# A change to a kernel

A Trainium2 kernel in raw Bass for eight cores. Each change is traced through the code before it is run; then its result is given, and at the end why.

## The inputs

From the reference program:

~~~python
kernel_name = 'mk_prb_d1_jaxref_2048_f94d7a'
def setup_inputs(seed: int = 0):
    np.random.seed(seed)
    _w = jnp.asarray
    def _L0_attn_setup():
        import jax, jax.numpy as jnp
        import numpy as np
        import math
        EMBED_DIM = 2048
        NUM_HEADS = 16
        HEAD_DIM = EMBED_DIM // NUM_HEADS
        ROPE_BASE = 10000.0
        def apply_rope(x):
            B, S, H, D = x.shape
            half = D // 2
            positions = jnp.arange(S, dtype=x.dtype)
            inv_freq = 1.0 / ROPE_BASE ** (jnp.arange(0, D, 2, dtype=x.dtype) / D)
            angles = positions[:, None] * inv_freq[None, :]
            sin = jnp.sin(angles)[None, :, None, :]
            cos = jnp.cos(angles)[None, :, None, :]
            x1, x2 = (x[..., :half], x[..., half:])
            return jnp.concatenate([x1 * cos - x2 * sin, x1 * sin + x2 * cos], axis=-1)
        key = jax.random.key(seed)
        ks = jax.random.split(key, 5)
        B, S, E = (2, 2048, EMBED_DIM)
        scale = 1.0 / math.sqrt(E)
        return {'x': jax.random.normal(ks[0], (B, S, E), dtype=jnp.float32), 'wq': jax.random.normal(ks[1], (E, E), dtype=jnp.float32) * scale, 'wk': jax.random.normal(ks[2], (E, E), dtype=jnp.float32) * scale, 'wv': jax.random.normal(ks[3], (E, E), dtype=jnp.float32) * scale, 'wo': jax.random.normal(ks[4], (E, E), dtype=jnp.float32) * scale}
    _L0_attn_in = _L0_attn_setup()
    def _L0_ffn_setup():
        import jax, jax.numpy as jnp
        import numpy as np
        B, S, D_IN, D_OUT = (4, 2048, 2048, 2048)
        EPS = 1e-10
        key = jax.random.key(seed)
        kx, kw, kb = jax.random.split(key, 3)
        x = jax.random.normal(kx, (B, S, D_IN), dtype=jnp.float32)
        weight = jax.random.normal(kw, (D_OUT, D_IN), dtype=jnp.float32) * 0.02
        bias = jax.random.normal(kb, (D_OUT,), dtype=jnp.float32) * 0.02
        return {'x': x, 'weight': weight, 'bias': bias}
    _L0_ffn_in = _L0_ffn_setup()
    _d = {
        "L0_attn_x": _L0_attn_in["x"],
        "L0_attn_wq": _L0_attn_in["wq"],
        "L0_attn_wk": _L0_attn_in["wk"],
        "L0_attn_wv": _L0_attn_in["wv"],
        "L0_attn_wo": _L0_attn_in["wo"],
        "L0_ffn_weight": _L0_ffn_in["weight"],
        "L0_ffn_bias": _L0_ffn_in["bias"],
    }
    _x0 = _d["L0_attn_x"]
    _d["L0_attn_x"] = jax.random.normal(jax.random.fold_in(jax.random.key(seed), 1), (8, 2048, 2048), dtype=_x0.dtype)
    del _x0
    return _d
~~~

## The kernel

This version passes the check below.

~~~python
import math
import numpy as np
import ml_dtypes
import concourse.bass as bass
import concourse.mybir as mybir
from concourse.bass_utils import run_bass_kernel_spmd
from contextlib import ExitStack
F32 = mybir.dt.float32
BF16 = mybir.dt.bfloat16
AF = mybir.ActivationFunctionType
ALU = mybir.AluOpType
AX = mybir.AxisListType
BF = ml_dtypes.bfloat16
E = 2048
S = 2048
H = 16
D = 128
NT = 16
CH = 4
NP = H // 2
INV_SQRT_D = 1.0 / math.sqrt(128.0)
LN_EPS = 1e-5
FFN_EPS = 1e-10
def make_ring():
    ring = []
    due = []
    for h in range(H):
        for c in range(CH):
            items = [("pair", h, c, j) for j in range(2 * c)]
            items += [("AB", h, c, 0), ("C", h, c, 0)]
            for it in items:
                ring.append(it)
                due = [(n - 1, x) for n, x in due]
                while due and due[0][0] == 0:
                    ring.append(due.pop(0)[1])
                if it[0] == "C":
                    due.append((3, ("RS", h, c, 0)))
    ring += [x for _, x in due]
    return ring
NET = 8
RING = make_ring()
R = len(RING)
IS_EXP = [k != "RS" for k, _, _, _ in RING]
EXP_OF = [sum(IS_EXP[:r]) for r in range(R)]
RING_OF_EXP = [r for r in range(R) if IS_EXP[r]]
NEXP = len(RING_OF_EXP)
POS = {RING[r]: r for r in range(R)}
FIRST_R = [min(r for r in range(R) if RING[r][1] == h) for h in range(H)]
def ring_pos(kind, h, c, j=0):
    return POS[(kind, h, c, j)]
MASK_DONE = {}
n_ = 0
for r_ in range(R):
    if RING[r_][0] == "AB":
        n_ += 2
        MASK_DONE[r_] = n_
    if RING[r_][0] == "C":
        n_ += 1
        MASK_DONE[r_] = n_
ADD_DONE = {}
FOLD_DONE = {}
DIAG_DONE = {}
n_ = 0
nd_ = 0
for r_ in range(R):
    k_, h_, c_, j_ = RING[r_]
    if k_ == "pair":
        if j_ == 0:
            ADD_DONE[r_] = n_ + 1
        else:
            n_ += 1
            ADD_DONE[r_] = n_
        if j_ == 2 * c_ - 1:
            n_ += 1
            FOLD_DONE[4 * h_ + c_] = n_
    if k_ == "AB" and c_:
        nd_ += 1
        DIAG_DONE[4 * h_ + c_] = nd_
UNITS = []
for c_ in range(CH):
    UNITS += [("K", 0, c_), ("Q", 0, c_), ("K", 1, c_), ("Q", 1, c_), ("V", 0, 2 * c_), ("V", 0, 2 * c_ + 1)]
NSTART = len(UNITS)
for g_ in range(1, NP):
    UNITS += [("V", g_, u) for u in range(8)]
    for h_ in (2 * g_, 2 * g_ + 1):
        UNITS += [("K", h_, c) for c in range(CH)] + [("Q", h_, c) for c in range(CH)]
QS_AT = NSTART + 24 * 3
UNITS.insert(QS_AT, ("QS", 0, 0))
NPROJ = len(UNITS)
UNITS += [("F", 0, m) for m in range(NT)]
UNIT_OF = {u: i for i, u in enumerate(UNITS)}
ROPES = [i for i, u in enumerate(UNITS) if u[0] in "KQ" and u[0] != "QS"]
ROPE_OF = {u: q for q, u in enumerate(ROPES)}
def last_unit_of_pair(kind, g):
    return max(i for i, u in enumerate(UNITS) if u[0] == kind and (u[1] == g if kind == "V" else u[1] // 2 == g))
FILL = [[] for _ in range(R)]
for g_ in range(NP):
    lo_ = FIRST_R[2 * g_]
    hi_ = FIRST_R[2 * g_ + 2] if g_ + 1 < NP else R
    if g_ + 1 < NP:
        first_ = min(i for i, u in enumerate(UNITS) if u[0] == "V" and u[1] == g_ + 1)
        units_ = list(range(first_, first_ + 24))
        if QS_AT == first_ - 1:
            units_ = [QS_AT] + units_
    else:
        lo_ += 8
        units_ = list(range(NPROJ, NPROJ + NT))
    steps_ = [(u, s) for u in units_ for s in range(1 if UNITS[u][0] == "QS" else 16)]
    n_it_ = hi_ - lo_
    for i_ in range(n_it_):
        a_ = len(steps_) * i_ // n_it_
        b_ = len(steps_) * (i_ + 1) // n_it_
        FILL[lo_ + i_] = steps_[a_:b_]
ENDS = [[u for u, s in f if s == (0 if UNITS[u][0] == "QS" else 15)] for f in FILL]
START = [("T", 0), ("T", 1), ("T", 2), ("T", 3)]
for c_ in range(CH):
    u_ = 6 * c_
    START += [("U", u_), ("U", u_ + 1)]
    for k_ in range(4):
        if c_ < 3:
            START.append(("T", 4 * c_ + 4 + k_))
        START.append(("U", u_ + 2 + k_))
NS = len(START)
def start_tile(k):
    return START[k][1] if 0 <= k < NS and START[k][0] == "T" else None
NQ = 32
QA_AT = {4 + 4 * k: k for k in range(NQ)}
QB_AT = {FIRST_R[6] + 26 + 5 * k: k for k in range(NQ)}
assert max(QA_AT) < FIRST_R[6] and max(QB_AT) < FIRST_R[14] - 8
P2_CB = [1, 1, 1, 1, 2, 2, 2, 2, 3, 3, 3, 3, 0, 0, 0, 0]
F_BUF = {0: 0, 1: 2, 2: 0, 3: 1}
O_BUF = {0: 2, 1: 1, 2: 2, 3: 0}
def build_nc():
    nc = bass.Bass("TRN2", target_bir_lowering=False)
    x_d = nc.dram_tensor("x", [S, E], F32, kind="ExternalInput").ap()
    wq_d = nc.dram_tensor("wq", [E, E], F32, kind="ExternalInput").ap()
    wk_d = nc.dram_tensor("wk", [E, E], F32, kind="ExternalInput").ap()
    wv_d = nc.dram_tensor("wv", [E, E], F32, kind="ExternalInput").ap()
    wo_d = nc.dram_tensor("wo", [E, E], F32, kind="ExternalInput").ap()
    wf_d = nc.dram_tensor("wf", [E, E], F32, kind="ExternalInput").ap()
    bias_d = nc.dram_tensor("fbias", [1, E], F32, kind="ExternalInput").ap()
    tab_d = nc.dram_tensor("tab", [128, 2 * S], F32, kind="ExternalInput").ap()
    tri_d = nc.dram_tensor("tri", [128, 128], BF16, kind="ExternalInput").ap()
    one_d = nc.dram_tensor("one", [128, 128], BF16, kind="ExternalInput").ap()
    idn_d = nc.dram_tensor("idn", [128, 128], BF16, kind="ExternalInput").ap()
    onf_d = nc.dram_tensor("onf", [128, 128], F32, kind="ExternalInput").ap()
    y_d = nc.dram_tensor("y", [S, E], F32, kind="ExternalOutput").ap()
    outT_d = nc.dram_tensor("outT_scr", [H, 128, S], BF16, kind="Internal").ap()
    wtT_d = nc.dram_tensor("wtT_scr", [NT, 128, E], BF16, kind="Internal").ap()
    yp_d = nc.dram_tensor("yp_scr", [NT, 128, 512], F32, kind="Internal").ap()
    ctx = ExitStack()
    def area(names_shapes):
        st = ExitStack()
        return st, [st.enter_context(nc.sbuf_tensor(n, s, d)) for n, s, d in names_shapes]
    with ctx:
        keep = lambda st: ctx.push(st.pop_all())
        st, (xnT, tri, one, idn, onf, epsv, bias3, accw, accr, scl, thr, nthr) = area([
            ("xnT", [128, NT * S], BF16), ("tri_s", [128, 128], BF16), ("one_s", [128, 128], BF16),
            ("idn_s", [128, 128], BF16), ("onf_s", [128, 128], F32), ("epsv", [128, 1], F32),
            ("bias3", [128, 1], F32), ("accw", [128, NQ], F32), ("accr", [128, 1], F32),
            ("scl", [128, 1], F32), ("thr", [128, 1], F32), ("nthr", [128, 1], F32)])
        keep(st)
        st, t = area([(f"mv{i}", [128, 2], F32) for i in range(4)] + [(f"rstd{i}", [128, 1], F32) for i in range(4)]
                     + [(f"nb{i}", [128, 1], F32) for i in range(4)] + [(f"st6{i}", [128, 24], F32) for i in range(2)])
        mv, rstd, nb, st6 = t[0:4], t[4:8], t[8:12], t[12:14]
        keep(st)
        st, (wk, wq, wv, v0) = area([("wk_s", [128, NT * 256], BF16), ("wq_s", [128, NT * 256], BF16),
                                     ("wv_s", [128, NT * 256], BF16), ("v0", [128, NT * 256], BF16)])
        st.close()
        st, (wb0, wb2) = area([("wb0", [128, NT * 512], BF16), ("wb2", [128, NT * 512], BF16)])
        keep(st)
        st, (tab,) = area([("tab_s", [128, 2 * S], F32)])
        st.close()
        st, (wb1,) = area([("wb1", [128, NT * 512], BF16)])
        keep(st)
        WB = [wb0, wb1, wb2]
        st, t = area([(f"{n}{i}", [128, S], BF16) for i in (1, 0, 2) for n in ("kT", "qT")] + [("v1", [128, NT * 256], BF16)])
        kT = [t[2], t[0], t[4]]
        qT = [t[3], t[1], t[5]]
        V = [v0, t[6]]
        st.close()
        st, OT = area([(f"ot{i}", [128, S], BF16) for i in range(8)])
        keep(st)
        st, t = area([(f"rr{i}", [128, 1024], BF16) for i in range(3)] + [(f"tt{i}", [128, 1024], BF16) for i in range(2)])
        RR, TT = t[0:3], t[3:5]
        st.close()
        st, t = area([("ot8", [128, S], BF16), ("ot9", [128, S], BF16), ("bs0", [128, 512], F32)])
        OT += t[0:2]
        bs0 = t[2]
        keep(st)
        st, t = area([(f"xst{i}", [128, E], F32) for i in range(4)] + [(f"xnn{i}", [128, E], BF16) for i in range(2)])
        XS, XN = t[0:4], t[4:6]
        st.close()
        att = ([(f"et{i}", [128, 1024], BF16) for i in range(NET)] + [("acc", [128, 1024], F32)]
               + [(f"accf{i}", [128, 512], BF16) for i in range(2)] + [(f"accd{i}", [128, 384], BF16) for i in range(2)]
               + [("lnr", [128, 512], F32)] + [(f"inv{i}", [128, 512], F32) for i in range(2)]
               + [(f"oT{i}", [128, S], BF16) for i in range(2)]
               + [(f"wst{i}", [128, 1024], F32) for i in range(2)] + [(f"qt{i}", [128, 1024], BF16) for i in range(2)]
               + [("wtT", [128, 1024], BF16)])
        st, t = area(att)
        ET, t = t[0:NET], t[NET:]
        acc, ACCF, ACCD, lnr, INV, oT, WST, QT, wtT = t[0], t[1:3], t[3:5], t[5], t[6:8], t[8:10], t[10:12], t[12:14], t[14]
        st.close()
        st, t = area([(f"ot{10 + i}", [128, S], BF16) for i in range(4)]
                     + [("bs1", [128, 512], F32), ("padb", [128, 7680 // 2 + (NET - 6) * 1024], BF16)]
                     + [(f"poT{i}", [128, S], BF16) for i in range(2)]
                     + [(f"xa{i}", [128, 512], F32) for i in range(4)] + [(f"ob{i}", [128, 512], F32) for i in range(3)])
        OT += t[0:4]
        BS, XA, OB = [bs0, t[4]], t[8:12], t[12:15]
        keep(st)
        pst = ExitStack()
        TP = [pst.enter_context(nc.psum_tensor(f"tp{i}", [128, 1024], BF16)) for i in range(4)]
        pst.close()
        SC = [ctx.enter_context(nc.psum_tensor(f"sc{i}", [128, 1024], F32)) for i in range(2)]
        PJ = [ctx.enter_context(nc.psum_tensor(f"pj{i}", [128, 512], F32)) for i in range(2)]
        PV = [ctx.enter_context(nc.psum_tensor(f"pv{i}", [128, 512], F32)) for i in range(2)]
        BANKS = [SC[0][:, 0:512], SC[0][:, 512:1024], SC[1][:, 0:512], SC[1][:, 512:1024],
                 PJ[0][:, :], PJ[1][:, :], PV[0][:, :], PV[1][:, :]]
        sem = lambda n: ctx.enter_context(nc.semaphore(n))
        pS, pP, pU, pT, p2F, p2O = [sem(n) for n in ("pS", "pP", "pU", "pT", "p2F", "p2O")]
        aE, aI, aU, aT, aR, aN, aQ = [sem(n) for n in ("aE", "aI", "aU", "aT", "aR", "aN", "aQ")]
        vM, vA, vD, vC, vX, vR, vN = [sem(n) for n in ("vM", "vA", "vD", "vC", "vX", "vR", "vN")]
        v0s, vSt, vAg, vNb, vT, vQs, vTh, vQ, v2 = [sem(n) for n in ("v0s", "vSt", "vAg", "vNb", "vT", "vQs", "vTh", "vQ", "v2")]
        gB = sem("gB")
        dX = [sem(f"dX{i}") for i in range(4)]
        dC, dTab = sem("dC"), sem("dTab")
        dWk, dWq, dWv = sem("dWk"), sem("dWq"), sem("dWv")
        dSo = [sem("dSo0"), sem("dSo1")]
        dWf = [sem("dWf0"), sem("dWf1")]
        dTw, dSw = sem("dTw"), sem("dSw")
        dWB = [sem(f"dWB{i}") for i in range(3)]
        dWO = [sem(f"dWO{i}") for i in range(3)]
        dXa = [sem(f"dXa{i}") for i in range(4)]
        dOb = [sem(f"dOb{i}") for i in range(3)]
        dOT = sem("dOT")
        dBs = [sem("dBs0"), sem("dBs1")]
        NCONST = 4 * 16
        def cols(t, off, n, width):
            return bass.AP(t, off, [[width, 128], [1, n]])
        with nc.Block("main") as block:
            @block.tensor
            def _(e):
                def transpose_tile(t):
                    if t == 0:
                        e.wait_ge(dC, NCONST)
                    e.wait_ge(aN, t + 1)
                    for hf in range(2):
                        if t >= 2:
                            e.wait_ge(aT if hf == 0 else vT, t - 1)
                        for b in range(8):
                            mm = e.transpose(TP[(2 * t + hf) % 4][:, b * 128:(b + 1) * 128],
                                             XN[t % 2][:, (8 * hf + b) * 128:(8 * hf + b + 1) * 128], idn[:, :])
                        mm.then_inc(pT, 1)
                def unit_step(u, s):
                    kind, a, c = UNITS[u]
                    bank = PJ[u % 2]
                    if s == 0:
                        if u >= 2 and u < NPROJ + 2:
                            e.wait_ge(aU, u - 1)
                        elif u >= 2:
                            e.wait_ge(v2, u - 1 - NPROJ)
                    if kind == "QS":
                        e.wait_ge(vQs, 1)
                        e.matmul(bank[:, 0:1], onf[:, :], accr[:, :], start=True, stop=True).then_inc(pU, 1)
                        return
                    if kind == "F":
                        if u == NPROJ and s == 0:
                            e.wait_ge(dWB[0], 16)
                        mm = e.matmul(bank[:, :], cols(xnT, s * S + c * 128, 128, NT * S),
                                      cols(WB[0], s * 512, 512, NT * 512), start=(s == 0), stop=(s == 15))
                    elif kind == "V":
                        if s == 0:
                            e.wait_ge(dWv, 16 * (a + 1))
                            if u < NSTART:
                                e.wait_ge(aT, 2 * c + 2)
                                e.wait_ge(vT, 2 * c + 2)
                        for k in (2 * s, 2 * s + 1):
                            tile, eb = 2 * c + k // 16, k % 16
                            mm = e.matmul(bank[:, (k // 16) * 256:(k // 16 + 1) * 256],
                                          cols(xnT, eb * S + tile * 128, 128, NT * S),
                                          cols(wv, eb * 256, 256, NT * 256), start=(eb == 0), stop=(eb == 15))
                    else:
                        if s == 0:
                            e.wait_ge(dWk if kind == "K" else dWq, 16 * (a // 2 + 1))
                            if u < NSTART:
                                e.wait_ge(aT, 4 * c + 4)
                                e.wait_ge(vT, 4 * c + 4)
                        w = wk if kind == "K" else wq
                        mm = e.matmul(bank[:, :], cols(w, s * 256 + (a % 2) * 128, 128, NT * 256),
                                      cols(xnT, s * S + c * 512, 512, NT * S), start=(s == 0), stop=(s == 15))
                    if s == 15:
                        mm.then_inc(pU, 1)
                def scores(r):
                    kind, h, c, j = RING[r]
                    sc = SC[r % 2]
                    if r >= 2:
                        e.wait_ge(aE, r - 1)
                    if kind == "RS":
                        ci = 4 * h + c
                        rab = ring_pos("AB", h, c)
                        ab = ET[EXP_OF[rab] % NET]
                        cc = ET[EXP_OF[ring_pos("C", h, c)] % NET]
                        e.wait_ge(vM, MASK_DONE[ring_pos("C", h, c)])
                        if c:
                            e.wait_ge(vA, FOLD_DONE[ci])
                            e.wait_ge(vD, DIAG_DONE[ci])
                            e.matmul(sc[:, 0:512], one[:, :], ACCF[ci % 2][:, :], start=True, stop=False)
                            e.matmul(sc[:, 128:512], one[:, :], ACCD[ci % 2][:, :], start=False, stop=False)
                            e.matmul(sc[:, 0:128], one[:, :], ab[:, 0:128], start=False, stop=False)
                        else:
                            e.matmul(sc[:, 0:512], one[:, :], ab[:, 0:512], start=True, stop=False)
                            e.matmul(sc[:, 128:512], one[:, :], ab[:, 512:896], start=False, stop=False)
                        e.matmul(sc[:, 384:512], one[:, :], ab[:, 896:1024], start=False, stop=False)
                        e.matmul(sc[:, 256:512], one[:, :], cc[:, 0:256], start=False, stop=True).then_inc(pS, 1)
                        return
                    k_, q_ = kT[h % 3], qT[h % 3]
                    e.wait_ge(vR, ROPE_OF[UNIT_OF[("Q", h, c)]] + 1)
                    kt = lambda i: k_[:, i * 128:(i + 1) * 128]
                    q0 = c * 512
                    if kind == "pair":
                        e.matmul(sc[:, 0:512], kt(2 * j), q_[:, q0:q0 + 512], start=True, stop=True)
                        e.matmul(sc[:, 512:1024], kt(2 * j + 1), q_[:, q0:q0 + 512], start=True, stop=True).then_inc(pS, 1)
                    elif kind == "AB":
                        e.matmul(sc[:, 0:512], kt(4 * c), q_[:, q0:q0 + 512], start=True, stop=True)
                        e.matmul(sc[:, 512:896], kt(4 * c + 1), q_[:, q0 + 128:q0 + 512], start=True, stop=True)
                        e.matmul(sc[:, 896:1024], kt(4 * c + 3), q_[:, q0 + 384:q0 + 512], start=True, stop=True).then_inc(pS, 1)
                    else:
                        e.matmul(sc[:, 0:256], kt(4 * c + 2), q_[:, q0 + 256:q0 + 512], start=True, stop=True).then_inc(pS, 1)
                def values(r):
                    kind, h, c, j = RING[r]
                    ci = 4 * h + c
                    pv = PV[ci % 2]
                    et = ET[EXP_OF[r] % NET]
                    first = kind == "pair" and j == 0 or kind == "AB" and c == 0
                    if first:
                        if ci >= 2:
                            e.wait_ge(vN, ci - 1)
                        e.wait_ge(aU, last_unit_of_pair("V", h // 2) + 1)
                    e.wait_ge(aE, r + 1)
                    if kind in ("AB", "C"):
                        e.wait_ge(vM, MASK_DONE[r])
                    v = lambda i: cols(V[(h // 2) % 2], i * 256 + (h % 2) * 128, 128, NT * 256)
                    if kind == "pair":
                        e.matmul(pv[:, :], v(2 * j), et[:, 0:512], start=first, stop=False)
                        e.matmul(pv[:, :], v(2 * j + 1), et[:, 512:1024], start=False, stop=False).then_inc(pP, 1)
                    elif kind == "AB":
                        e.matmul(pv[:, :], v(4 * c), et[:, 0:512], start=first, stop=False)
                        e.matmul(pv[:, 128:512], v(4 * c + 1), et[:, 512:896], start=False, stop=False)
                        e.matmul(pv[:, 384:512], v(4 * c + 3), et[:, 896:1024], start=False, stop=False).then_inc(pP, 1)
                    else:
                        e.matmul(pv[:, 256:512], v(4 * c + 2), et[:, 0:256], start=False, stop=True).then_inc(pP, 1)
                for ev, x in START:
                    if ev == "T":
                        transpose_tile(x)
                    else:
                        for s in range(16):
                            unit_step(x, s)
                scores(0)
                scores(1)
                for i in range(R):
                    if i + 2 < R:
                        scores(i + 2)
                    if i and IS_EXP[i - 1]:
                        values(i - 1)
                    for u, s in FILL[i]:
                        unit_step(u, s)
                def ffn_group(n):
                    cb = P2_CB[n]
                    if n % 4 == 0:
                        e.wait_ge(dWB[F_BUF[cb]], {1: 16, 2: 32, 3: 16}[cb])
                    for t in range(4):
                        b = (n % 2) * 4 + t
                        tt = (n % 4) * 4 + t
                        if n == 0:
                            e.wait_ge(aE, R)
                        elif n == 1:
                            if t < 2:
                                e.wait_ge(v2, NT)
                            else:
                                e.wait_ge(vN, 4 * H)
                        else:
                            e.wait_ge(v2, NT + 4 * (n - 2) + t + 1)
                        for s in range(16):
                            mm = e.matmul(BANKS[b], cols(xnT, s * S + tt * 128, 128, NT * S),
                                          cols(WB[F_BUF[cb]], s * 512, 512, NT * 512), start=(s == 0), stop=False)
                    mm.then_inc(p2F, 1)
                def out_group(n):
                    cb = P2_CB[n]
                    if n == 0:
                        e.wait_ge(dOT, 14 * 16)
                    if n % 4 == 0:
                        e.wait_ge(dWO[O_BUF[cb]], {1: 16, 2: 16, 3: 16, 0: 32}[cb])
                    for t in range(4):
                        b = (n % 2) * 4 + t
                        tt = (n % 4) * 4 + t
                        if cb == 0:
                            e.wait_ge(v2, NT + 4 * (n - 2) + t + 1)
                        for hh in range(H):
                            src = OT[hh] if hh < 14 else oT[hh % 2]
                            mm = e.matmul(BANKS[b], src[:, tt * 128:(tt + 1) * 128],
                                          cols(WB[O_BUF[cb]], hh * 512, 512, NT * 512),
                                          start=(cb == 0 and hh == 0), stop=(hh == H - 1))
                        mm.then_inc(p2O, 1)
                ffn_group(0)
                for n in range(1, 12):
                    ffn_group(n)
                    out_group(n - 1)
                for n in range(11, 16):
                    out_group(n)
            @block.scalar
            def _(e):
                def rstd_of(t):
                    e.wait_ge(vAg, t + 1)
                    if t == 0:
                        e.wait_ge(v0s, 2)
                    if t >= 4:
                        e.wait_ge(aN, t - 3)
                    e.activation(out=rstd[t % 4][:, :], in_=mv[t % 4][:, 1:2], func=AF.Ln,
                                 bias=epsv[:, :]).then_inc(aR, 1)
                    e.wait_ge(aR, 2 * t + 1)
                    e.activation(out=rstd[t % 4][:, :], in_=rstd[t % 4][:, :], func=AF.Exp,
                                 scale=-0.5).then_inc(aR, 1)
                def normalize(t):
                    e.wait_ge(vNb, t + 1)
                    e.wait_ge(aR, 2 * t + 2)
                    if t >= 2:
                        e.wait_ge(pT, 2 * (t - 2) + 2)
                    e.activation(out=XN[t % 2][:, :], in_=XS[t % 4][:, :], func=AF.Identity,
                                 scale=rstd[t % 4][:, :], bias=nb[t % 4][:, :]).then_inc(aN, 1)
                def evac_first_half(t):
                    e.wait_ge(pT, 2 * t + 1)
                    e.activation(out=bass.AP(xnT, t * 128, [[NT * S, 128], [S, 8], [1, 128]]),
                                 in_=TP[(2 * t) % 4][:, :], func=AF.Copy).then_inc(aT, 1)
                def evac_unit(u):
                    kind, a, c = UNITS[u]
                    e.wait_ge(pU, u + 1)
                    if kind == "QS":
                        e.activation(out=scl[:, :], in_=PJ[u % 2][:, 0:1], func=AF.Copy,
                                     scale=1.0 / float(E * E)).then_inc(aU, 1)
                    elif kind == "V":
                        if a >= 2:
                            e.wait_ge(pP, EXP_OF[ring_pos("C", 2 * (a - 2) + 1, 3)] + 1)
                        e.activation(out=cols(V[a % 2], 2 * c * 256, 512, NT * 256), in_=PJ[u % 2][:, :],
                                     func=AF.Copy).then_inc(aU, 1)
                    else:
                        q = ROPE_OF[u]
                        if q >= 3:
                            e.wait_ge(vX, q - 2)
                        e.activation(out=RR[q % 3][:, 0:512], in_=PJ[u % 2][:, :], func=AF.Copy).then_inc(aU, 1)
                def exps(r):
                    kind, h, c, j = RING[r]
                    sc = SC[r % 2]
                    if kind == "RS":
                        ci = 4 * h + c
                        e.wait_ge(pS, r + 1)
                        if ci:
                            e.wait_ge(aI, ci)
                        e.activation(out=lnr[:, :], in_=sc[:, 0:512], func=AF.Ln).then_inc(aE, 1)
                        e.wait_ge(aE, r + 1)
                        if ci >= 2:
                            e.wait_ge(vN, ci - 1)
                        e.activation(out=INV[ci % 2][:, :], in_=lnr[:, :], func=AF.Exp, scale=-1.0).then_inc(aI, 1)
                        return
                    x = EXP_OF[r]
                    if x >= NET:
                        rp = RING_OF_EXP[x - NET]
                        kp, hp, cp, jp = RING[rp]
                        e.wait_ge(pP, x - NET + 1)
                        if kp == "pair":
                            e.wait_ge(vA, ADD_DONE[rp])
                        else:
                            e.wait_ge(pS, ring_pos("RS", hp, cp) + 1)
                            if kp == "AB" and cp:
                                e.wait_ge(vD, DIAG_DONE[4 * hp + cp])
                    e.wait_ge(pS, r + 1)
                    n = 256 if kind == "C" else 1024
                    e.activation(out=ET[x % NET][:, 0:n], in_=sc[:, 0:n], func=AF.Exp, scale=INV_SQRT_D,
                                 bias=bias3[:, :]).then_inc(aE, 1)
                def magnitudes(k):
                    e.wait_ge(dWf[k % 2], 16 * (k // 2 + 1))
                    if k:
                        e.wait_ge(aQ, k)
                    e.activation(out=QT[0][:, :], in_=WST[k % 2][:, :], func=AF.Abs,
                                 accum_out=accw[:, k:k + 1]).then_inc(aQ, 1)
                for k in range(-4, NS):
                    if k >= 0:
                        ev, x = START[k]
                        if ev == "T":
                            evac_first_half(x)
                        else:
                            evac_unit(x)
                    t = start_tile(k + 2)
                    if t is not None:
                        normalize(t)
                    t = start_tile(k + 3)
                    if t is not None:
                        rstd_of(t)
                exps(0)
                exps(1)
                for i in range(R):
                    if i + 2 < R:
                        exps(i + 2)
                    for u in ENDS[i]:
                        if u < NPROJ:
                            evac_unit(u)
                    if i in QA_AT:
                        magnitudes(QA_AT[i])
                e.wait_ge(pS, R)
                e.wait_ge(pP, NEXP)
                e.wait_ge(vN, 4 * H)
                e.dma_start(out=BS[1][:, :], in_=bass.AP(bias_d.tensor, 512, [[0, 128], [1, 512]])).then_inc(dBs[1], 16)
                for hh in range(4, 14):
                    if hh == 4:
                        e.wait_ge(dSo[0], 7 * 16)
                        e.wait_ge(dSo[1], 7 * 16)
                    e.dma_start(out=OT[OT_ORDER[hh]][:, :],
                                in_=bass.AP(outT_d.tensor, OT_ORDER[hh] * 128 * S, [[S, 128], [1, S]])).then_inc(dOT, 16)
                for n in range(4 * NT):
                    cb, tt = P2_CB[n // 4], (n % 16)
                    a = NT + n
                    e.wait_ge(v2, a + 1)
                    e.dma_start(out=bass.AP(y_d.tensor, tt * 128 * E + cb * 512, [[E, 128], [1, 512]]),
                                in_=OB[a % 3][:, :]).then_inc(dOb[a % 3], 16)
                for b in range(3):
                    e.wait_ge(dOb[b], 16 * len([a for a in range(5 * NT) if a % 3 == b]))
            @block.vector
            def _(e):
                def stats(t):
                    e.wait_ge(dX[t % 4], 16 * (t // 4 + 1))
                    if t >= 2:
                        e.wait_ge(vAg, t - 1)
                    for j in range(4):
                        bn = e.bn_stats(st6[t % 2][:, 6 * j:6 * j + 6], XS[t % 4][:, 512 * j:512 * (j + 1)])
                    bn.then_inc(vSt, 1)
                    e.wait_ge(vSt, t + 1)
                    if t >= 4:
                        e.wait_ge(vNb, t - 3)
                        e.wait_ge(aR, 2 * (t - 4) + 2)
                    e.bn_aggr(mv[t % 4][:, :], st6[t % 2][:, :]).then_inc(vAg, 1)
                def mean_term(t):
                    e.wait_ge(aR, 2 * t + 2)
                    e.wait_ge(vAg, t + 1)
                    if t >= 4:
                        e.wait_ge(aN, t - 3)
                    e.tensor_scalar(out=nb[t % 4][:, :], in0=mv[t % 4][:, 0:1], scalar1=rstd[t % 4][:, :],
                                    scalar2=-1.0, op0=ALU.mult, op1=ALU.mult).then_inc(vNb, 1)
                def evac_second_half(t):
                    e.wait_ge(pT, 2 * t + 2)
                    e.tensor_copy(bass.AP(xnT, 8 * S + t * 128, [[NT * S, 128], [S, 8], [1, 128]]),
                                  bass.AP(TP[(2 * t + 1) % 4], 0, [[1024, 128], [128, 8], [1, 128]])).then_inc(vT, 1)
                def rotate(u):
                    kind, h, c = UNITS[u]
                    q = ROPE_OF[u]
                    rr, tt = RR[q % 3], TT[q % 2]
                    e.wait_ge(aU, u + 1)
                    e.tensor_copy(rr[0:64, 512:1024], rr[64:128, 0:512]).then_inc(vC, 1)
                    e.tensor_copy(rr[64:128, 512:1024], rr[0:64, 0:512]).then_inc(vC, 1)
                    if q == 0:
                        e.wait_ge(dTab, 16)
                    if q >= 2:
                        e.wait_ge(vR, q - 1)
                    e.wait_ge(vC, 2 * q + 2)
                    e.tensor_tensor(out=tt[:, :], in0=rr[:, :], in1=tab[:, c * 1024:(c + 1) * 1024],
                                    op=ALU.mult).then_inc(vX, 1)
                    if h >= 3 and c == 0:
                        e.wait_ge(pS, ring_pos("C", h - 3, 3) + 1)
                    e.wait_ge(vX, q + 1)
                    dst = kT[h % 3] if kind == "K" else qT[h % 3]
                    e.tensor_tensor(out=dst[:, c * 512:(c + 1) * 512], in0=tt[:, 0:512], in1=tt[:, 512:1024],
                                    op=ALU.add).then_inc(vR, 1)
                def after_exp(r):
                    kind, h, c, j = RING[r]
                    ci = 4 * h + c
                    et = ET[EXP_OF[r] % NET]
                    e.wait_ge(aE, r + 1)
                    if kind == "pair" and j > 0:
                        n = ADD_DONE[r]
                        prev = ET[EXP_OF[ring_pos("pair", h, c, 0)] % NET] if j == 1 else acc
                        if n > 1:
                            e.wait_ge(vA, n - 1)
                        e.tensor_tensor(out=acc[:, :], in0=prev[:, :], in1=et[:, :], op=ALU.add).then_inc(vA, 1)
                        if j == 2 * c - 1:
                            e.wait_ge(vA, n)
                            if ci >= 2:
                                e.wait_ge(pS, ring_pos("RS", (ci - 2) // 4, (ci - 2) % 4) + 1)
                            e.tensor_tensor(out=ACCF[ci % 2][:, :], in0=acc[:, 0:512], in1=acc[:, 512:1024],
                                            op=ALU.add).then_inc(vA, 1)
                    elif kind == "AB":
                        tri2 = bass.AP(tri, 0, [[128, 128], [0, 2], [1, 128]])
                        blk = bass.AP(et, 0, [[1024, 128], [512, 2], [1, 128]])
                        e.tensor_tensor(out=blk, in0=blk, in1=tri2, op=ALU.mult).then_inc(vM, 1)
                        e.tensor_tensor(out=et[:, 896:1024], in0=et[:, 896:1024], in1=tri[:, :], op=ALU.mult).then_inc(vM, 1)
                        if c:
                            e.wait_ge(vM, MASK_DONE[r])
                            if ci >= 2:
                                e.wait_ge(pS, ring_pos("RS", (ci - 2) // 4, (ci - 2) % 4) + 1)
                            e.tensor_tensor(out=ACCD[ci % 2][:, :], in0=et[:, 128:512], in1=et[:, 512:896],
                                            op=ALU.add).then_inc(vD, 1)
                    elif kind == "C":
                        e.tensor_tensor(out=et[:, 0:128], in0=et[:, 0:128], in1=tri[:, :], op=ALU.mult).then_inc(vM, 1)
                def normalize_out(r):
                    _, h, c, _ = RING[r]
                    ci = 4 * h + c
                    e.wait_ge(pP, EXP_OF[ring_pos("C", h, c)] + 1)
                    e.wait_ge(aI, ci + 1)
                    if h >= 2 and c == 0:
                        e.wait_ge(dSo[h % 2], 16 * (h // 2))
                    e.tensor_tensor(out=oT[h % 2][:, c * 512:(c + 1) * 512], in0=PV[ci % 2][:, :],
                                    in1=INV[ci % 2][:, :], op=ALU.mult).then_inc(vN, 1)
                def ternary(k):
                    if k == 0:
                        e.wait_ge(aU, QS_AT + 1)
                        e.tensor_scalar(out=thr[:, :], in0=scl[:, :], scalar1=0.5, scalar2=0.5 * FFN_EPS,
                                        op0=ALU.mult, op1=ALU.add).then_inc(vTh, 1)
                        e.wait_ge(vTh, 1)
                        e.tensor_scalar(out=nthr[:, :], in0=thr[:, :], scalar1=-1.0, scalar2=None,
                                        op0=ALU.mult).then_inc(vTh, 1)
                        e.wait_ge(vTh, 2)
                    e.wait_ge(dWf[k % 2], 16 * ((NQ + k) // 2 + 1))
                    if k:
                        e.wait_ge(dTw, 16 * k)
                        e.wait_ge(vQ, 3 * k)
                    e.tensor_scalar(out=QT[0][:, :], in0=WST[k % 2][:, :], scalar1=thr[:, :], scalar2=scl[:, :],
                                    op0=ALU.is_gt, op1=ALU.mult).then_inc(vQ, 1)
                    e.tensor_scalar(out=QT[1][:, :], in0=WST[k % 2][:, :], scalar1=nthr[:, :], scalar2=scl[:, :],
                                    op0=ALU.is_lt, op1=ALU.mult).then_inc(vQ, 1)
                    e.wait_ge(vQ, 3 * k + 2)
                    e.tensor_tensor(out=QT[0][:, :], in0=QT[0][:, :], in1=QT[1][:, :], op=ALU.subtract).then_inc(vQ, 1)
                def out_tile(a):
                    if a < NT:
                        e.wait_ge(pU, NPROJ + a + 1)
                        bank = PJ[(NPROJ + a) % 2][:, :]
                    else:
                        n = a - NT
                        e.wait_ge(p2O, n + 1)
                        bank = BANKS[((n // 4) % 2) * 4 + n % 4]
                    if a < 4 * NT:
                        e.wait_ge(gB, a + 1)
                    else:
                        e.wait_ge(dXa[a % 4], 16 * (a // 4 + 1))
                    if a >= 3:
                        e.wait_ge(dOb[a % 3], 16 * (a // 3))
                    e.tensor_tensor(out=OB[a % 3][:, :], in0=bank, in1=XA[a % 4][:, :], op=ALU.add).then_inc(v2, 1)
                e.memset(epsv[:, :], LN_EPS).then_inc(v0s, 1)
                e.memset(bias3[:, :], -3.0).then_inc(v0s, 1)
                for k in range(-4, NS):
                    if k >= 0:
                        ev, x = START[k]
                        if ev == "T":
                            evac_second_half(x)
                        elif UNITS[x][0] in ("K", "Q"):
                            rotate(x)
                    t = start_tile(k + 3)
                    if t is not None:
                        mean_term(t)
                    t = start_tile(k + 4)
                    if t is not None:
                        stats(t)
                after_exp(0)
                for i in range(R):
                    if i + 1 < R:
                        if IS_EXP[i + 1]:
                            after_exp(i + 1)
                        else:
                            normalize_out(i + 1)
                    for u in ENDS[i - 1] if i else []:
                        if UNITS[u][0] in ("K", "Q"):
                            rotate(u)
                        elif UNITS[u][0] == "F":
                            out_tile(UNITS[u][2])
                    if i == max(QA_AT) + 2:
                        e.wait_ge(aQ, NQ)
                        e.tensor_reduce(out=accr[:, :], in_=accw[:, :], axis=AX.X, op=ALU.add).then_inc(vQs, 1)
                    if i in QB_AT:
                        ternary(QB_AT[i])
                for u in ENDS[R - 1]:
                    out_tile(UNITS[u][2])
                for n in range(4 * NT):
                    out_tile(NT + n)
            @block.gpsimd
            def _(e):
                def load_w(t, d, g, s):
                    e.dma_start(out=t[:, :], in_=bass.AP(d.tensor, g * 256, [[E, 128], [E * 128, NT], [1, 256]])).then_inc(s, 16)
                def load_wo(cb, buf):
                    e.dma_start(out=WB[buf][:, :],
                                in_=bass.AP(wo_d.tensor, cb * 512, [[E, 128], [E * 128, NT], [1, 512]])).then_inc(dWO[buf], 16)
                def add_bias(a):
                    cb = 0 if a < NT else P2_CB[(a - NT) // 4]
                    if a % NT == 0:
                        e.wait_ge(dBs[cb % 2], 16 * (cb // 2 + 1))
                    e.wait_ge(dXa[a % 4], 16 * (a // 4 + 1))
                    e.tensor_tensor(out=XA[a % 4][:, :], in0=XA[a % 4][:, :], in1=BS[cb % 2][:, :], op=ALU.add).then_inc(gB, 1)
                e.wait_ge(dX[2], 16)
                load_w(wk, wk_d, 0, dWk)
                load_w(wq, wq_d, 0, dWq)
                load_w(wv, wv_d, 0, dWv)
                for g in range(1, NP):
                    if g == 1:
                        e.wait_ge(pU, NSTART)
                    else:
                        e.wait_ge(pU, last_unit_of_pair("V", g - 1) + 1)
                    load_w(wv, wv_d, g, dWv)
                    e.wait_ge(pU, last_unit_of_pair("K", g - 1) + 1)
                    load_w(wk, wk_d, g, dWk)
                    e.wait_ge(pU, last_unit_of_pair("Q", g - 1) + 1)
                    load_w(wq, wq_d, g, dWq)
                e.wait_ge(vX, len(ROPES))
                load_wo(1, 1)
                for a in range(4 * NT):
                    add_bias(a)
                    if a == NT + 11:
                        e.wait_ge(p2F, 4)
                        load_wo(2, 2)
                    if a == 2 * NT + 11:
                        e.wait_ge(p2F, 8)
                        load_wo(3, 0)
                    if a == 3 * NT + 3:
                        e.wait_ge(p2O, 2 * NT)
                        load_wo(0, 2)
            @block.sync
            def _(e):
                def load_wf(k):
                    kk = k % NQ
                    if k == 0:
                        e.wait_ge(aN, NT)
                        e.wait_ge(pT, 2 * NT)
                    if k >= 2 and k - 2 < NQ:
                        e.wait_ge(aQ, k - 1)
                    elif k >= 2:
                        e.wait_ge(vQ, 3 * (k - 2 - NQ) + 2)
                    e.dma_start(out=WST[k % 2][:, :],
                                in_=bass.AP(wf_d.tensor, (kk // 2) * 128 * E + (kk % 2) * 1024, [[E, 128], [1, 1024]])
                                ).then_inc(dWf[k % 2], 16)
                def load_wt(cb, buf):
                    e.dma_start(out=WB[buf][:, :],
                                in_=bass.AP(wtT_d.tensor, cb * 512, [[E, 128], [E * 128, NT], [1, 512]])).then_inc(dWB[buf], 16)
                def load_xa(a):
                    if a >= 4:
                        e.wait_ge(v2, a - 3)
                    n = a - NT
                    if a < NT:
                        src = bass.AP(x_d.tensor, a * 128 * E, [[E, 128], [1, 512]])
                    elif P2_CB[n // 4] > 0:
                        src = bass.AP(x_d.tensor, (n % 16) * 128 * E + P2_CB[n // 4] * 512, [[E, 128], [1, 512]])
                    else:
                        if n == 3 * NT:
                            for b in range(3):
                                e.wait_ge(dOb[b], 16 * len([m for m in range(NT) if m % 3 == b]))
                        src = bass.AP(yp_d.tensor, (n % 16) * 128 * 512, [[512, 128], [1, 512]])
                    e.dma_start(out=XA[a % 4][:, :], in_=src).then_inc(dXa[a % 4], 16)
                def load_bias(cb):
                    e.dma_start(out=BS[cb % 2][:, :], in_=bass.AP(bias_d.tensor, cb * 512, [[0, 128], [1, 512]])).then_inc(dBs[cb % 2], 16)
                for t, d in ((idn, idn_d), (tri, tri_d), (one, one_d), (onf, onf_d)):
                    e.dma_start(out=t[:, :], in_=d).then_inc(dC, 16)
                for t in range(NT):
                    if t >= 4:
                        e.wait_ge(aN, t - 3)
                    e.dma_start(out=XS[t % 4][:, :], in_=bass.AP(x_d.tensor, t * 128 * E, [[E, 128], [1, E]])).then_inc(dX[t % 4], 16)
                    if t == 3:
                        e.dma_start(out=tab[:, :], in_=tab_d).then_inc(dTab, 16)
                load_wf(0)
                load_wf(1)
                nload = 2
                for i in range(R):
                    if i in QA_AT:
                        load_wf(nload)
                        nload += 1
                    k = QB_AT.get(i - 1)
                    if k is not None:
                        e.wait_ge(vQ, 3 * k + 3)
                        if k:
                            e.wait_ge(dSw, 16 * k)
                        e.dma_start_transpose(bass.AP(wtT, 0, [[1024, 128], [128, 8], [1, 128]]), QT[0][:, :]).then_inc(dTw, 16)
                        if nload < 2 * NQ:
                            load_wf(nload)
                            nload += 1
                    k = QB_AT.get(i - 2)
                    if k is not None:
                        e.wait_ge(dTw, 16 * (k + 1))
                        e.dma_start(out=bass.AP(wtT_d.tensor, (8 * (k % 2)) * 128 * E + (k // 2) * 128,
                                                [[E, 128], [128 * E, 8], [1, 128]]),
                                    in_=bass.AP(wtT, 0, [[1024, 128], [128, 8], [1, 128]])).then_inc(dSw, 16)
                    if RING[i][0] == "RS" and RING[i][2] == 3 and RING[i][1] < 14:
                        h = RING[i][1]
                        e.wait_ge(vN, 4 * h + 4)
                        e.dma_start(out=bass.AP(outT_d.tensor, h * 128 * S, [[S, 128], [1, S]]), in_=oT[h % 2][:, :]).then_inc(dSo[h % 2], 16)
                    if i == FIRST_R[14]:
                        e.wait_ge(dSw, 16 * NQ)
                        e.wait_ge(pU, NPROJ)
                        load_wt(0, 0)
                        e.wait_ge(vQ, 3 * NQ)
                        e.wait_ge(dTw, 16 * NQ)
                        e.wait_ge(vR, len(ROPES))
                        load_bias(0)
                        for a in range(4):
                            load_xa(a)
                    if i == FIRST_R[14] + 6:
                        e.wait_ge(pP, EXP_OF[ring_pos("C", 13, 3)] + 1)
                        load_wt(1, 2)
                        e.wait_ge(pS, ring_pos("C", 13, 3) + 1)
                        e.wait_ge(vR, len(ROPES))
                        e.wait_ge(dSo[0], 16 * 5)
                        e.wait_ge(dSo[1], 16 * 5)
                        for hh in range(4):
                            e.dma_start(out=OT[OT_ORDER[hh]][:, :],
                                        in_=bass.AP(outT_d.tensor, OT_ORDER[hh] * 128 * S, [[S, 128], [1, S]])).then_inc(dOT, 16)
                    for u in ENDS[i - 1] if i else []:
                        if UNITS[u][0] == "F":
                            m = UNITS[u][2]
                            e.wait_ge(v2, m + 1)
                            e.dma_start(out=bass.AP(yp_d.tensor, m * 128 * 512, [[512, 128], [1, 512]]),
                                        in_=OB[m % 3][:, :]).then_inc(dOb[m % 3], 16)
                            load_xa(m + 4)
                for u in ENDS[R - 1]:
                    m = UNITS[u][2]
                    e.wait_ge(v2, m + 1)
                    e.dma_start(out=bass.AP(yp_d.tensor, m * 128 * 512, [[512, 128], [1, 512]]),
                                in_=OB[m % 3][:, :]).then_inc(dOb[m % 3], 16)
                    load_xa(m + 4)
                e.wait_ge(pU, NPROJ + NT)
                load_wt(2, 0)
                for a in range(NT + 4, 5 * NT):
                    load_xa(a)
                    if a == 2 * NT - 1:
                        e.wait_ge(gB, NT)
                        load_bias(2)
                    if a == 2 * NT + 3:
                        e.wait_ge(p2O, NT)
                        load_wt(3, 1)
                        e.wait_ge(gB, 2 * NT)
                        load_bias(3)
                for b in range(3):
                    e.wait_ge(dOb[b], 16 * len([a for a in range(5 * NT) if a % 3 == b]))
    return nc
OT_ORDER = [0, 1, 8, 9, 2, 3, 4, 5, 6, 7, 10, 11, 12, 13]
def _consts():
    pos = np.arange(S, dtype=np.float64)
    invf = 1.0 / (10000.0 ** (np.arange(0, D, 2, dtype=np.float64) / D))
    ang = invf[:, None] * pos[None, :]
    cos = np.cos(ang).astype(np.float32)
    sin = np.sin(ang).astype(np.float32)
    c2 = np.concatenate([cos, cos], axis=0).reshape(128, CH, 1, 512)
    s2 = np.concatenate([-sin, sin], axis=0).reshape(128, CH, 1, 512)
    tab = np.ascontiguousarray(np.concatenate([c2, s2], axis=2).reshape(128, 2 * S))
    tri = np.triu(np.ones((128, 128), np.float32)).astype(BF)
    one = np.ones((128, 128), BF)
    idn = np.eye(128, dtype=np.float32).astype(BF)
    onf = np.ones((128, 128), np.float32)
    return tab, tri, one, idn, onf
def kernel(L0_attn_x, L0_attn_wq, L0_attn_wk, L0_attn_wv, L0_attn_wo,
           L0_ffn_weight, L0_ffn_bias):
    x = np.ascontiguousarray(np.asarray(L0_attn_x, dtype=np.float32))
    wq = np.ascontiguousarray(np.asarray(L0_attn_wq, dtype=np.float32))
    wk = np.ascontiguousarray(np.asarray(L0_attn_wk, dtype=np.float32))
    wv = np.ascontiguousarray(np.asarray(L0_attn_wv, dtype=np.float32))
    wo = np.ascontiguousarray(np.asarray(L0_attn_wo, dtype=np.float32))
    wf = np.ascontiguousarray(np.asarray(L0_ffn_weight, dtype=np.float32))
    fb = np.ascontiguousarray(np.asarray(L0_ffn_bias, dtype=np.float32)).reshape(1, E)
    tab, tri, one, idn, onf = _consts()
    nc = build_nc()
    in_maps = []
    for b in range(8):
        in_maps.append({
            "x": x[b], "wq": wq, "wk": wk, "wv": wv, "wo": wo, "wf": wf,
            "fbias": fb, "tab": tab, "tri": tri, "one": one, "idn": idn, "onf": onf,
        })
    res = run_bass_kernel_spmd(nc, in_maps, core_ids=list(range(8)))
    out = np.stack([np.asarray(r["y"], dtype=np.float32) for r in res.results], axis=0)
    return out
~~~

## The check

Each version is built for the chip and then run in the instruction-level simulator with its race detector on. The run must end, and the outputs must be finite and agree with the reference within bounds. A version can fail by a data race, a semaphore race, a deadlock, NaN or inf, wrong values, a read of memory that it has not written, or a refusal by the build. The simulator fills memory that was never written with NaN and refuses most reads of bytes that still belong to an earlier tile.

## Change 1, to the kernel above

~~~diff
--- before.py
+++ after.py
@@ -90,6 +90,7 @@
 UNITS += [("F", 0, m) for m in range(NT)]
 UNIT_OF = {u: i for i, u in enumerate(UNITS)}
 ROPES = [i for i, u in enumerate(UNITS) if u[0] in "KQ" and u[0] != "QS"]
+QSTART = sum(u < NSTART for u in ROPES)
 ROPE_OF = {u: q for q, u in enumerate(ROPES)}
 def last_unit_of_pair(kind, g):
     return max(i for i, u in enumerate(UNITS) if u[0] == kind and (u[1] == g if kind == "V" else u[1] // 2 == g))
@@ -224,6 +225,7 @@
         gB = sem("gB")
         dX = [sem(f"dX{i}") for i in range(4)]
         dC, dTab = sem("dC"), sem("dTab")
+        dHs = [sem(f"dHs{i}") for i in range(3)]
         dWk, dWq, dWv = sem("dWk"), sem("dWq"), sem("dWv")
         dSo = [sem("dSo0"), sem("dSo1")]
         dWf = [sem("dWf0"), sem("dWf1")]
@@ -553,13 +555,17 @@
                     q = ROPE_OF[u]
                     rr, tt = RR[q % 3], TT[q % 2]
                     e.wait_ge(aU, u + 1)
-                    e.tensor_copy(rr[0:64, 512:1024], rr[64:128, 0:512]).then_inc(vC, 1)
-                    e.tensor_copy(rr[64:128, 512:1024], rr[0:64, 0:512]).then_inc(vC, 1)
+                    if u < NSTART:
+                        e.tensor_copy(rr[0:64, 512:1024], rr[64:128, 0:512]).then_inc(vC, 1)
+                        e.tensor_copy(rr[64:128, 512:1024], rr[0:64, 0:512]).then_inc(vC, 1)
                     if q == 0:
                         e.wait_ge(dTab, 16)
                     if q >= 2:
                         e.wait_ge(vR, q - 1)
-                    e.wait_ge(vC, 2 * q + 2)
+                    if u < NSTART:
+                        e.wait_ge(vC, 2 * q + 2)
+                    else:
+                        e.wait_ge(dHs[q % 3], 32 * ((q - QSTART) // 3 + 1))
                     e.tensor_tensor(out=tt[:, :], in0=rr[:, :], in1=tab[:, c * 1024:(c + 1) * 1024],
                                     op=ALU.mult).then_inc(vX, 1)
                     if h >= 3 and c == 0:
@@ -750,6 +756,12 @@
                     e.dma_start(out=XA[a % 4][:, :], in_=src).then_inc(dXa[a % 4], 16)
                 def load_bias(cb):
                     e.dma_start(out=BS[cb % 2][:, :], in_=bass.AP(bias_d.tensor, cb * 512, [[0, 128], [1, 512]])).then_inc(dBs[cb % 2], 16)
+                def swap_halves(u):
+                    q = ROPE_OF[u]
+                    rr = RR[q % 3]
+                    e.wait_ge(aU, u + 1)
+                    e.dma_start(out=rr[0:64, 512:1024], in_=rr[64:128, 0:512]).then_inc(dHs[q % 3], 16)
+                    e.dma_start(out=rr[64:128, 512:1024], in_=rr[0:64, 0:512]).then_inc(dHs[q % 3], 16)
                 for t, d in ((idn, idn_d), (tri, tri_d), (one, one_d), (onf, onf_d)):
                     e.dma_start(out=t[:, :], in_=d).then_inc(dC, 16)
                 for t in range(NT):
@@ -762,6 +774,9 @@
                 load_wf(1)
                 nload = 2
                 for i in range(R):
+                    for u in ENDS[i - 1] if i else []:
+                        if UNITS[u][0] in ("K", "Q"):
+                            swap_halves(u)
                     if i in QA_AT:
                         load_wf(nload)
                         nload += 1
~~~

### Trace

1. Hunks in order.
   - `QSTART = sum(u < NSTART for u in ROPES)`: a constant counting start-phase rope units.
   - `dHs`: three new semaphores.
   - `rotate`: the two `tensor_copy` half swaps and the `vC` wait stay only for `u < NSTART`. Later units wait `dHs[q % 3]` for `32 * ((q - QSTART) // 3 + 1)`.
   - `swap_halves(u)` on the sync queue: wait `aU`, then two SBUF to SBUF DMAs inside `RR[q % 3]`, each adding 16 to `dHs[q % 3]`.
   - The sync ring loop calls it at the top of iteration `i` for K/Q units of `ENDS[i - 1]`.

2. Constants. The start phase has, per `c_`, four K/Q units and two V units, so NSTART = 24 and QSTART = 16. Start ropes are q = 0..15. Their `vC` waits are 2q+2, with two increments per rope and no gaps before them, so the last is 32. `vC` is not waited on later.

3. Does the `dHs` count match per slot? q=16 uses slot 1 and waits 32. q=17 uses slot 2 and waits 32. q=18 uses slot 0, 2//3 = 0, and waits 32. q=19 uses slot 1 again, 3//3+1 = 2, and waits 64. A middle rope, q=64: slot 1, 48//3+1 = 17, and slot 1 has seen 16,19,...,64, which is 17 pairs. The last rope, q=127 (16 heads × 8 = 128 ropes): slot 1, 111//3+1 = 38; 16..127 by 3 is 38 pairs. Counts agree.

4. Can another pair's increments meet a wait? The next pair on the slot is q+3. Its issue follows `e.wait_ge(aU, u + 1)`; that `aU` increment is the evacuation of q+3, which first ran `e.wait_ge(vX, q - 2)`, here vX >= q+1, the multiply of rope q. That multiply stands behind its own `dHs` wait on the vector queue. So at most one pair per slot is in flight, and 32 more requires both DMAs in full. The Trainium skill's DMA page says only the full 16 per DMA means data landed; the wait takes both in full, so no partial mixture can satisfy it.

5. Data hazards in `RR`.
   - RAW, ACT to DMA: `swap_halves` waits `aU >= u + 1`, incremented by the copy into `RR[q % 3][:, 0:512]`. `aU` is raised by every unit below `NPROJ` in order on one engine.
   - RAW, DMA to multiply: the `dHs` wait precedes the `tensor_tensor`. The multiply also keeps its `aU` wait for the unswapped half.
   - WAR, DMA write over columns 512:1024 against multiply q-3: closed through `aU` and the ACT wait on `vX`.
   - WAR, ACT overwriting 0:512 while the DMA of q-3 still reads: multiply q-3 waited for both DMAs, and ACT waits for that multiply.
   - The two DMAs against each other: one reads 64:128 columns 0:512 and writes 0:64 columns 512:1024; the other reads 0:64 columns 0:512 and writes 64:128 columns 512:1024. No overlap, so their lack of mutual order is harmless.
   - Changeover: q=16 on slot 1 follows q=13. ACT waits vX >= 14, the multiply of q=13, which had waited for its `vC` copies.

6. Later owners of the bytes. `rr`/`tt` take 10240 bytes per partition, and `ot8`, `ot9`, `bs0` take 4096+4096+2048 = 10240 at the same place. `load_bias(0)` and the OT loads come after `e.wait_ge(vR, len(ROPES))`. The last add follows the last multiply, which follows the last swap DMA, so those reuses are ordered.

7. Deadlock: the vector queue now depends on the sync queue, which itself waits on ACT and vector. R = 16 × 24 = 384 ring items. Each pair of heads spans 48 items and gets 24 units, or 384 steps, so 8 steps an item and one unit about every two items. At most one rope ends per item.
   - Vector iteration i rotates `ENDS[i - 1]`, needing the top of sync iteration i, hence all of sync iteration i-1.
   - Sync i-1 may wait `vN` for an RS at ring i-1: `normalize_out(i - 1)` runs in vector iteration i-2, earlier. It may wait `vQ, 3 * k + 3` for `QB_AT.get(i - 2)`: `ternary` ran in vector iteration i-2. Earlier again.
   - Sync i-1 may wait `aQ` through `load_wf`. In iteration 4 the load is number 2 and waits aQ >= 1, given by `magnitudes(0)` in ACT iteration 4.

8. Does ACT iteration i-1 need the rotation of `ENDS[i - 1]` or `ENDS[i - 2]`? Its `exps(i + 1)` needs `scores(i + 1)`. For an RS, that waits on masks and folds of a C about four items back, done in earlier vector iterations. For other kinds it waits `vR` of Q(h, c). Within a fill group the units of the first head finish by 16/24 of it, and the second head is used another 24 items after the group, so no recent rope is required. `evac_unit` needs vX of rope q-3, several items earlier. Evacuating V needs old `pP`. The chain always goes to smaller indices.

9. Edge at the last rope. It ends in `ENDS[FIRST_R[14] - 1]`. At `i == FIRST_R[14]` sync waits `e.wait_ge(vR, len(ROPES))`. Would it wait before issuing the swap that vector needs? The swap call is at the loop top, above this block, so the DMA is already issued. Vector iteration FIRST_R[14] needs nothing later from sync before rotating. The gpsimd wait on `vX` of all ropes also resolves.

10. Coverage: `ENDS` holds only units from index 24 on. `UNITS[u][0] in ("K", "Q")` excludes QS, V and F, the same test as in the vector loop, so every non-start rotation has a swap. The last group's `ENDS[R - 1]` holds only F units.

11. Legality. Both DMAs are bf16 to bf16, contiguous rows of 512 elements, partitions in dim 0, SBUF to SBUF on an HWDGE queue. `dma_start_transpose` is on this same queue; the Trainium skill's DMA page says a transpose next to ordinary DMAs needs nothing. Semaphores rise by three to under 70 of the 256 on the core, of which some are reserved. No SBUF or PSUM is added. Values are a byte copy, equal to the removed bf16 copies.

12. Weighing: the riskiest new access is the swap DMA writing `rr[..., 512:1024]` while the multiply three ropes back might read; `e.wait_ge(vX, q - 2)` before the `aU` increment closes it. The deadlock risk is closed by the call standing at the loop top. No fault was found, so the forecast is that this version passes.

Verdict before the run: it passes the check (chance of passing: 92 in 100).

### Result

The version passed the check. It also gave the right result on a Trainium2 chip.

## Why change 1 passed

A near version deadlocked:

~~~text
DeadlockException: Deadlock detected!
simulate(): machine quiescent with 5 timeline(s) still parked — deadlock:
  Core 0: ACT waits for DVE, DVE waits for SP, SP waits for ACT.
  Core 0: ACT is stuck at I-10086 (EventSemaphore, just before kernel.py:419): vAg (Sem121) is 5 and must be >= 6. DVE I-12781 (BNStatsAggregate, kernel.py:540) would add 1, but comes 13 instructions after I-12768, where DVE is stuck; 10 more instructions would add to it.
[cut]
~~~

From that version to this one:

~~~diff
--- before.py
+++ after.py
@@ -91,4 +91,5 @@
 UNIT_OF = {u: i for i, u in enumerate(UNITS)}
 ROPES = [i for i, u in enumerate(UNITS) if u[0] in "KQ" and u[0] != "QS"]
+QSTART = sum(u < NSTART for u in ROPES)
 ROPE_OF = {u: q for q, u in enumerate(ROPES)}
 def last_unit_of_pair(kind, g):
@@ -220,5 +221,5 @@
         pS, pP, pU, pT, p2F, p2O = [sem(n) for n in ("pS", "pP", "pU", "pT", "p2F", "p2O")]
         aE, aI, aU, aT, aR, aN, aQ = [sem(n) for n in ("aE", "aI", "aU", "aT", "aR", "aN", "aQ")]
-        vM, vA, vD, vX, vR, vN = [sem(n) for n in ("vM", "vA", "vD", "vX", "vR", "vN")]
+        vM, vA, vD, vC, vX, vR, vN = [sem(n) for n in ("vM", "vA", "vD", "vC", "vX", "vR", "vN")]
         v0s, vSt, vAg, vNb, vT, vQs, vTh, vQ, v2 = [sem(n) for n in ("v0s", "vSt", "vAg", "vNb", "vT", "vQs", "vTh", "vQ", "v2")]
         gB = sem("gB")
@@ -555,9 +556,15 @@
                     rr, tt = RR[q % 3], TT[q % 2]
                     e.wait_ge(aU, u + 1)
+                    if u < NSTART:
+                        e.tensor_copy(rr[0:64, 512:1024], rr[64:128, 0:512]).then_inc(vC, 1)
+                        e.tensor_copy(rr[64:128, 512:1024], rr[0:64, 0:512]).then_inc(vC, 1)
                     if q == 0:
                         e.wait_ge(dTab, 16)
                     if q >= 2:
                         e.wait_ge(vR, q - 1)
-                    e.wait_ge(dHs[q % 3], 32 * (q // 3 + 1))
+                    if u < NSTART:
+                        e.wait_ge(vC, 2 * q + 2)
+                    else:
+                        e.wait_ge(dHs[q % 3], 32 * ((q - QSTART) // 3 + 1))
                     e.tensor_tensor(out=tt[:, :], in0=rr[:, :], in1=tab[:, c * 1024:(c + 1) * 1024],
                                     op=ALU.mult).then_inc(vX, 1)
@@ -764,7 +771,4 @@
                     if t == 3:
                         e.dma_start(out=tab[:, :], in_=tab_d).then_inc(dTab, 16)
-                for u in range(NSTART):
-                    if UNITS[u][0] in ("K", "Q"):
-                        swap_halves(u)
                 load_wf(0)
                 load_wf(1)
~~~

Moving the half swap to the sync queue makes DVE wait on SP, so SP must never stand, ahead of a swap, behind something that DVE does only after its wait for that swap. The start phase is where that breaks.

In the near version, the start swaps stood after all the x loads, while `rotate` waited on `dHs` from the first rope. The message says ACT waits for DVE, DVE for SP and SP for ACT, with `vAg` at 5 and 6 needed. By the printed loops, DVE at k=4 runs `rotate(0)` before `stats(5)`, so `vAg` stays at 5. ACT then stops in `rstd_of(5)` after five normalizes. With `aN` at 5, SP stands at the load of tile 9, whose `e.wait_ge(aN, t - 3)` needs 6. The swap DVE needs lies behind that load.

Here `if u < NSTART` keeps both `tensor_copy` swaps and `e.wait_ge(vC, 2 * q + 2)` on DVE, so the start phase needs nothing from SP beyond loads. Later ropes are safe because `swap_halves(u)` opens sync iteration i, ahead of that iteration's other waits. At `i == FIRST_R[14]` it precedes `e.wait_ge(vR, len(ROPES))`. `QSTART` restarts the `dHs` count at q=16. The deciding rule, that each queue executes its waits in order, shows in the code and the message.

The trace in hindsight. Steps 7 and 9 decided it: sync work is traced back to earlier iterations, and the last swap is issued before the `vR` wait. Steps 3 to 5 close the count and reuse risks in `RR`.

One step has false numbers. Step 7: "Each pair of heads spans 48 items and gets 24 units". Except for head 15, each head's last RS falls three items into the next head, so `FIRST_R[2]` is 47, the first pair's fill range has 47 items and the last pair spans 49. Nor does every pair get 24 units: the fourth also gets `QS`, and the last gets the 16 `F` units instead. A fill slice still holds at most nine steps, under 16, so the claim of one rope per item stands.

The trace did not contrast the start phase with a swap placed behind the x loads. The pass agrees with its finding that no cycle through SP remains, and the chip run gave the right result.

To carry over. When a copy moves from a compute engine to a DMA queue that also issues throttled loads, find where each new DMA stands in that queue and check that no earlier wait there depends on work that comes, on the engine that waits for this DMA, only after that engine's wait for it.
